# A change to a kernel

A Trainium2 kernel in Tile for eight cores. Each change is traced through the code before it is run; then its result is given, and at the end why.

## The inputs

From the reference program:

~~~python
kernel_name = 'mk_macaron_d1_jaxref_r8_f65872'
~~~

The reference program's inputs, by name, type and shape, before any split over the cores:

~~~text
L0_attn_x: bfloat16 [16, 256, 128]
L0_attn_context: bfloat16 [2, 256, 96]
L0_attn_Wq: bfloat16 [128, 1024]
L0_attn_Wk: bfloat16 [96, 1024]
L0_attn_Wv: bfloat16 [96, 1024]
L0_attn_Wout: bfloat16 [1024, 128]
L0_attn_bout: bfloat16 [128]
L0_ffn_gate_w: bfloat16 [8, 128]
L0_ffn_gate_b: bfloat16 [8]
L0_ffn_expert_bias: bfloat16 [8]
L0_ffn_w1: bfloat16 [8, 128, 512]
L0_ffn_b1: bfloat16 [8, 512]
L0_ffn_w2: bfloat16 [8, 512, 128]
L0_ffn_b2: bfloat16 [8, 128]
~~~

## The kernel

This version passes the check below.

~~~python
from contextlib import ExitStack
from itertools import islice
from concourse import mybir
import concourse.masks as masks
F32 = mybir.dt.float32
BF16 = mybir.dt.bfloat16
I32 = mybir.dt.int32
ALU = mybir.AluOpType
ACT = mybir.ActivationFunctionType
AX = mybir.AxisListType
P = 128
D = 128
NCH = 4
NE = 8
NFF = 4
H = 8
NK = 4
C = 96
LOGIT_SCALE = 1.5 * (128 ** -0.5)
GROUPS = [(0, 1), (2, 3)]
VST = 130
SAFE = (64.0 / 1.5) ** 2
CAP = 96
FLAG = 2
F16 = mybir.dt.float16
GV = 512 + NK * VST
CORES = ("core_a", "core_b", "hbm")
def input_shard_spec():
    return {
        "L0_attn_x": (CORES, None, None),
        "L0_attn_Wq": (None, CORES),
        "L0_attn_Wk": (None, CORES),
        "L0_attn_Wv": (None, CORES),
        "L0_attn_Wout": (CORES, None),
    }
def kernel(tc, ins, outs):
    nc = tc.nc
    g = lambda k: ins[k][tuple(slice(None) for _ in ins[k].shape)]
    out = outs[0]
    with ExitStack() as st:
        cp = st.enter_context(tc.sbuf_pool(name="const", bufs=1))
        wk = st.enter_context(tc.sbuf_pool(name="work", bufs=2))
        ps = st.enter_context(tc.psum_pool(name="ps", bufs=1))
        def big(shape, dt=F32):
            return ps.tile(shape, dt, name="big", tag="big", bufs=4)
        def yt(shape, dt=F32):
            return ps.tile(shape, dt, name="yt", tag="yt", bufs=2)
        def sm(shape, dt=F32):
            return ps.tile(shape, dt, name="sm", tag="sm", bufs=2)
        x_sb = cp.tile([P, NCH, D], BF16, name="x_sb")
        xv = g("L0_attn_x").flatten_outer_dims().rearrange("(p c) d -> p c d", c=NCH)
        nc.sync.dma_start(out=x_sb[:], in_=xv)
        w1s = cp.tile([P, NE, 512], BF16, name="w1s")
        w1 = cp.tile([P, NE, 512], BF16, name="w1")
        w2 = cp.tile([P, NE, NFF, D], BF16, name="w2")
        def load_w1(e, n):
            if e >= 4:
                v = g("L0_ffn_w1")[e:e + n].rearrange("e d f -> d e f")
                nc.sync.dma_start(out=w1s[1:, e:e + n, :], in_=v[1:])
                return
            nc.sync.dma_start(out=w1s[:, e:e + n, :], in_=g("L0_ffn_w1")[e:e + n].rearrange("e d f -> d e f"))
        def load_w0(e, n):
            v = g("L0_ffn_w1")[e:e + n].rearrange("e d f -> d e f")
            nc.sync.dma_start(out=w0r[1:, e - 4:e - 4 + n, :], in_=v[0:1].broadcast_to([P - 1, n, 512]))
        def load_w2(e, n):
            nc.sync.dma_start(out=w2[:, e:e + n], in_=g("L0_ffn_w2")[e:e + n].rearrange("e (p j) d -> p e j d", j=NFF))
        zer = cp.tile([P, P], BF16, name="zer")
        nc.vector.memset(zer[:], 0.0)
        gw = cp.tile([NE, D], BF16, name="gw")
        nc.scalar.dma_start(out=gw[:], in_=g("L0_ffn_gate_w"))
        gb = cp.tile([P, 2, NE], BF16, name="gb")
        ctx_n = cp.tile([P, NK, C], BF16, name="ctx_n")
        idb = cp.tile([P, P], BF16, name="idb")
        masks.make_identity(nc, idb[:])
        b1z = cp.tile([P, 512], BF16, name="b1z")
        nc.vector.memset(b1z[:], 0.0)
        nc.scalar.dma_start(out=b1z[0:NE, :], in_=g("L0_ffn_b1"))
        wv = cp.tile([C, D], BF16, name="wv")
        wo = cp.tile([P, D], BF16, name="wo")
        wkk = cp.tile([C, D], BF16, name="wkk")
        wq = cp.tile([P, D], BF16, name="wq")
        b1r = cp.tile([P, 512], BF16, name="b1r")
        w0r = cp.tile([P, 4, 512], BF16, name="w0r")
        nc.gpsimd.memset(b1r[:].bitcast(F32), 0.0)
        load_w1(0, 2)
        nc.sync.dma_start(out=ctx_n[:], in_=g("L0_attn_context").flatten_outer_dims().rearrange("(p k) c -> p k c", k=NK))
        nc.sync.dma_start(out=wq[:], in_=g("L0_attn_Wq"))
        nc.sync.dma_start(out=wkk[:], in_=g("L0_attn_Wk"))
        nc.sync.dma_start(out=wv[:], in_=g("L0_attn_Wv"))
        load_w1(2, 2)
        nc.sync.dma_start(out=wo[:], in_=g("L0_attn_Wout"))
        nc.sync.dma_start(out=b1r[0:1, :], in_=g("L0_ffn_b1")[3:4, :])
        load_w2(0, 2)
        load_w1(4, 2)
        load_w0(4, 2)
        nc.gpsimd.dma_start(out=gb[:, 0, :], in_=g("L0_ffn_gate_b")[None, :].broadcast_to([P, NE]))
        nc.gpsimd.dma_start(out=gb[:, 1, :], in_=g("L0_ffn_expert_bias")[None, :].broadcast_to([P, NE]))
        tri = cp.tile([P, P], BF16, name="tri")
        ecb = cp.tile([P, NE], BF16, name="ecb")
        iot = cp.tile([P, NE * CAP], F16, name="iot")
        jcol = cp.tile([P, NE], F32, name="jcol")
        idh = cp.tile([P, P], F16, name="idh")
        oneh = cp.tile([P, P], F16, name="oneh")
        frac = cp.tile([CAP, CAP], BF16, name="frac")
        nc.gpsimd.iota(iot[:], pattern=[[1, NE * CAP]], base=0, channel_multiplier=0, allow_small_or_imprecise_dtypes=True)
        masks.make_upper_triangular(nc, tri[:], val=1.0, diag=False)
        nc.gpsimd.iota(jcol[:], pattern=[[CAP, NE]], base=0, channel_multiplier=0, allow_small_or_imprecise_dtypes=True)
        nc.gpsimd.tensor_scalar(ecb[:], jcol[:], 1.0 / P, None, ALU.mult)
        b2 = cp.tile([NE, D], BF16, name="b2")
        b2r = cp.tile([CAP, NE, D], BF16, name="b2r")
        bo = cp.tile([P, D], BF16, name="bo")
        ones = cp.tile([P, P], BF16, name="ones")
        nc.vector.memset(ones[:], 1.0)
        eps = cp.tile([P, 1], F32, name="eps")
        nc.vector.memset(eps[:], 1e-5)
        pre = cp.tile([P, 4], BF16, name="pre")
        nc.scalar.activation(pre[:], ones[:, 0:4], ACT.Sqrt)
        mhalf = cp.tile([P, NCH], F32, name="mhalf")
        nc.vector.memset(mhalf[:], -0.5)
        gv = cp.tile([P, GV], BF16, name="gv")
        rank = cp.tile([P, NCH, NE], F32, name="rank")
        def more_consts():
            nc.gpsimd.tensor_copy(idh[:], idb[:])
            nc.gpsimd.memset(oneh[:], 1.0)
            nc.gpsimd.memset(frac[:], 0.0)
            nc.gpsimd.memset(frac[:64], 1.0 / 64)
            nc.gpsimd.iota(jcol[:], pattern=[[CAP, NE]], base=0, channel_multiplier=1, allow_small_or_imprecise_dtypes=True)
            nc.gpsimd.memset(gv[:, 512:].rearrange("p (k v) -> p k v", v=VST)[:, :, 128:130], 1.0)
        cmax = cp.tile([P, 4], F32, name="cmax")
        csum = cp.tile([P, 4], F32, name="csum")
        lg1 = cp.tile([P, NCH, NE], F32, name="lg1")
        amat = cp.tile([P, P], BF16, name="amat")
        ez = cp.tile([P, 4, P], BF16, name="ez")
        nc.vector.memset(ez[:], 0.0)
        gb32 = cp.tile([P, NE], F32, name="gb32")
        gwT = cp.tile([P, NE], BF16, name="gwT")
        sgw = cp.tile([P, NE], F32, name="sgw")
        every = cp.tile([P, 8, GV], BF16, name="every")
        def fold_mm(e):
            f_p = big([P, 512])
            nc.tensor.matmul(f_p[:], amat[:], w1s[:, e, :], start=True, stop=e >= 3)
            if e < 3:
                nc.tensor.matmul(f_p[:], ez[:, e, :], b1z[:], start=False, stop=True)
            return f_p
        def fold_w1(e, f_p=None):
            if e >= 4:
                nc.vector.tensor_tensor(w1[:, e, :], w1s[:, e, :], w0r[:, e - 4, :], ALU.subtract)
                return
            f_p = f_p or fold_mm(e)
            if e < 2:
                nc.scalar.copy(w1[:, e, :], f_p[:])
            elif e == 2:
                nc.vector.tensor_copy(w1[:, e, :], f_p[:])
            else:
                nc.vector.tensor_tensor(w1[:, e, :], f_p[:], b1r[:], ALU.add)
        micro = []
        def tick():
            if micro and next(micro[0], micro) is micro:
                micro.clear()
        class Phase:
            stats = None
            parts = None
        def norm_stats(S, mv, rs):
            n, cs, x = S.n, S.cs, S.x
            stats = S.stats
            if stats is None:
                stats = wk.tile([P, n, 6], F32, name="stats")
                for i, c in enumerate(cs):
                    nc.vector.bn_stats(stats[:, i, :], x[:, c, :])
            for i, c in enumerate(cs):
                nc.vector.bn_aggr(mv[:, i, :], stats[:, i, :])
            S.mv, S.rs = mv, rs
            ve = wk.tile([P, n], F32, name="ve")
            if S is SA or S is SB:
                nc.scalar.activation(ve[:], mv[:, :, 1], ACT.Sqrt, bias=eps[:])
                return ve
            nc.vector.tensor_scalar(ve[:], mv[:, :, 1], 1e-5, None, ALU.add)
            nc.gpsimd.tensor_tensor(rs, ve[:], mhalf[:, 0:n], ALU.pow)
        def norm_rows(S, one=False, eng=nc.vector):
            n, cs, x, mv, rs = S.n, S.cs, S.x, S.mv, S.rs
            f = 1 if one else 0
            if S.hi is None:
                S.hi = wk.tile([P, n, D], BF16, name="hi")
                if one:
                    nc.gpsimd.memset(S.hi[:, :, 0:1], 1.0)
            for i, c in enumerate(cs):
                eng.tensor_scalar(S.hi[:, i, f:], x[:, c, f:], mv[:, i, 0:1], rs[:, i:i + 1], ALU.subtract, ALU.mult)
        def act_rows(S, nmr):
            for i, c in enumerate(S.cs):
                nc.scalar.activation(S.hi[:, i, 1:], S.x[:, c, 1:], ACT.Identity, bias=nmr[:, i:i + 1], scale=S.rs[:, i:i + 1])
        def norm_T(S):
            n = S.n
            t_p = sm([P, n * P], BF16)
            for i in range(n):
                nc.tensor.transpose(t_p[:, i * P:(i + 1) * P], S.hi[:, i, :], idb[:])
            S.t_p = t_p
        def norm_hiT(S):
            S.hiT = wk.tile([P, S.n * P], BF16, name="hiT")
            nc.vector.tensor_copy(S.hiT[:], S.t_p[:])
        def norm_steps(S, one=False, eng=nc.vector):
            S.hi = None
            mv = wk.tile([P, S.n, 2], F32, name="mv")
            rs = wk.tile([P, S.n], F32, name="rs")
            norm_stats(S, mv, rs[:])
            yield
            norm_rows(S, one=one, eng=eng)
            yield
            norm_T(S)
            norm_hiT(S)
            yield
        def split_x(S, eng):
            x = S.x[:, S.cs[0]:S.cs[-1] + 1, :]
            S.parts = wk.tile([P, 2, S.n, D], BF16, name="parts")
            eng.tensor_copy(S.parts[:, 0], x)
            eng.tensor_tensor(S.parts[:, 1], x, S.parts[:, 0], ALU.subtract)
        def gate_steps(S, low):
            n, cs, x = S.n, S.cs, S.x
            a = slice(cs[0], cs[-1] + 1)
            sh = [P, n, NE]
            T = lambda name, shape=sh, dt=F32: wk.tile(shape, dt, name=f"{name}{n}")
            if low and S.parts is None:
                split_x(S, nc.vector)
            m = 1 + low
            xT = T("xT", [P, m * n * P], BF16)
            for k in range(m):
                t_p = sm([P, n * P], BF16)
                for i, c in enumerate(cs):
                    r = S.parts[:, k, i, :] if low else x[:, c, :]
                    nc.tensor.transpose(t_p[:, i * P:(i + 1) * P], r, idb[:])
                h = slice(k * n * P, (k + 1) * n * P)
                if S is TA or k == 1:
                    nc.vector.tensor_copy(xT[:, h], t_p[:])
                else:
                    nc.scalar.copy(xT[:, h], t_p[:])
                yield
            lg_p = sm(sh)
            for i in range(n):
                for k in range(i, m * n, n):
                    nc.tensor.matmul(lg_p[:, i, :], xT[:, k * P:(k + 1) * P], gwT[:], start=k == i, stop=k + n >= m * n)
            yield
            mv, rs = S.mv, S.rs
            ms = T("ms") if low else S.ms
            if low:
                nc.vector.tensor_tensor(ms[:], sgw[:, None, :].broadcast_to(sh), mv[:, :, 0:1].broadcast_to(sh), ALU.mult)
            l0 = T("l0")
            nc.vector.tensor_tensor(l0[:], lg_p[:], ms[:], ALU.subtract)
            yield
            if low:
                S.lg = T("lg")[:]
            else:
                S.lg = lg1[:, a, :]
            for i in range(n):
                nc.vector.scalar_tensor_tensor(S.lg[:, i, :], l0[:, i, :], rs[:, i:i + 1], gb32[:], ALU.mult, ALU.add)
            yield
            mx = T("mx", [P, n])
            nc.vector.tensor_reduce(mx[:], S.lg, op=ALU.max, axis=AX.X)
            yield
            S.oh = T("oh", sh, BF16)
            nc.vector.tensor_tensor(S.oh[:], S.lg, mx[:, :, None].broadcast_to(sh), ALU.is_ge)
            yield
        def route_steps(S, r):
            n, oh = S.n, S.oh
            sh = [P, n, NE]
            T = lambda name, shape=sh, dt=F32: wk.tile(shape, dt, name=f"{name}{n}")
            pos = sm(sh)
            nc.tensor.matmul(pos[:], ones[:], ecb[:, None, :].broadcast_to(sh), start=True, stop=False)
            nc.tensor.matmul(pos[:, 1::2, :], ones[:], oh[:, 0::2, :], start=False, stop=False)
            nc.tensor.matmul(pos[:], tri[:], oh[:], start=False, stop=True)
            ct = (yt if S is SA or S is SB else sm)([P, n // 2, NE])
            nc.tensor.matmul(ct[:], ones[:], oh[:, 0::2, :], start=True, stop=False)
            nc.tensor.matmul(ct[:], ones[:], oh[:, 1::2, :], start=False, stop=True)
            yield
            p1 = T("p1")
            nc.vector.tensor_tensor(p1[:], pos[:], oh[:], ALU.mult)
            yield
            sl = T("sl", [P, n])
            nc.vector.tensor_reduce(sl[:], p1[:], op=ALU.add, axis=AX.X)
            dg = T("dg", [P, n, P], F16)
            for i in range(n):
                nc.gpsimd.tensor_scalar(dg[:, i, :], idh[:], sl[:, i:i + 1], None, ALU.mult)
            yield
            S.pd = T("pd", [P, n, NE * CAP], BF16)
            for i in range(n):
                nc.vector.tensor_scalar(S.pd[:, i, :], iot[:], sl[:, i:i + 1], None, ALU.is_equal)
                yield
            nc.vector.tensor_reduce(cmax[:, r:r + 1], ct[:], op=ALU.max, axis=AX.XY)
            nc.vector.tensor_reduce(csum[:, r:r + 1], ct[:], op=ALU.add, axis=AX.XY)
            yield
            sr_p = sm([P, n * P])
            nc.tensor.matmul(sr_p[:], oneh[:], dg[:].rearrange("p n t -> p (n t)"), start=True, stop=True)
            sr = T("sr", [P, n * P], F16)
            nc.scalar.copy(sr[:], sr_p[:])
            yield
            S.pc = T("pc", [P, NE, n * P], BF16)
            for e in range(NE):
                nc.vector.tensor_scalar(S.pc[:, e, :], sr[:], jcol[:, e:e + 1], None, ALU.is_equal)
                yield
        class Sparse:
            def __init__(self, R, i0, S, acc, dst, pe_b2=False, last=yt):
                self.bank = last
                self.R, self.i0, self.S, self.acc, self.dst = R, i0, S, acc, dst
                self.pe_b2, self.then = pe_b2, None
                self.xg, self.hs, self.ys, self.c_p = {}, {}, {}, {}
            def disp(self, q):
                xg_p = big([P, 4, CAP])
                for i in range(2):
                    nc.tensor.matmul(xg_p[:].rearrange("p e s -> p (e s)"), self.S.hi[:, i, :], self.R.pd[:, self.i0 + i, q * 4 * CAP:(q + 1) * 4 * CAP], start=i == 0, stop=i == 1)
                xg = self.xg[q] = wk.tile([P, 4, CAP], BF16, name="xg", bufs=4)
                nc.scalar.copy(xg[:], xg_p[:])
            def head(self, e):
                hs = self.hs[e] = wk.tile([P, NFF, CAP], BF16, name="hs", bufs=4)
                h_p = big([P, NFF, CAP])
                for j in range(NFF):
                    nc.tensor.matmul(h_p[:, j, :], w1[:, e, :].rearrange("d (p j) -> d j p", j=NFF)[:, j, :], self.xg[e // 4][:, e % 4, :], start=True, stop=True)
                nc.scalar.activation(hs[:], h_p[:], ACT.Relu)
            def tail(self, e):
                q, k = divmod(e, 2)
                last = q == 3
                if k == 0 or last:
                    self.y_p = (self.bank if last else yt)([P, 2 - last, D])
                y = self.y_p[:CAP, k * (not last), :]
                hs = self.hs.pop(e)
                for j in range(NFF):
                    nc.tensor.matmul(y, hs[:, j, :], w2[:, e, j, :], start=j == 0, stop=j == NFF - 1 and not self.pe_b2)
                if self.pe_b2:
                    nc.tensor.matmul(y, frac[:], b2r[:, e, :], start=False, stop=True)
                if last:
                    if k == 0:
                        self.ys[q] = wk.tile([P, 2, D], BF16, name="ys", bufs=8)
                    o = self.ys[q][:CAP, k, :]
                    if self.pe_b2:
                        nc.scalar.copy(o, y)
                    else:
                        nc.vector.tensor_tensor(o, y, b2r[:CAP, e, :], ALU.add)
                elif k == 1:
                    ys = self.ys[q] = wk.tile([P, 2, D], BF16, name="ys", bufs=8)
                    if self.pe_b2:
                        nc.scalar.copy(ys[:CAP], self.y_p[:CAP])
                        return
                    nc.vector.tensor_tensor(ys[:CAP], self.y_p[:CAP], b2r[:CAP, q * 2:(q + 1) * 2, :], ALU.add)
            def comb_part(self, i, e0, e1):
                if e0 == 0:
                    self.c_p[i] = big([P, D])
                t = self.i0 + i
                for e in range(e0, e1):
                    nc.tensor.matmul(self.c_p[i][:], self.R.pc[:CAP, e, t * P:(t + 1) * P], self.ys[e // 2][:CAP, e % 2, :], start=e == 0, stop=e == NE - 1)
                if e1 == NE:
                    self.comb_out(i)
            def comb(self, i):
                self.comb_part(i, 0, NE)
            def comb_both(self):
                for e0, e1 in ((0, 6), (6, NE)):
                    for i in range(2):
                        self.comb_part(i, e0, e1)
            def comb_out(self, i):
                c_p = self.c_p.pop(i)
                c = self.S.cs[i]
                nc.vector.scalar_tensor_tensor(self.dst(i), c_p[:], 0.5, self.S.x[:, c, :], ALU.mult, ALU.add)
                A = self.then
                if A is not None:
                    if i == 0:
                        A.stats = wk.tile([P, A.n, 6], F32, name="stats")
                    nc.vector.bn_stats(A.stats[:, i, :], self.dst(i))
        def ffn_setup(x, cs):
            S = Phase()
            S.x, S.cs, S.n = x, cs, len(cs)
            return S
        def onehot_T(S):
            N = S.n * P
            ot_p = sm([NE, N], BF16)
            for i in range(S.n):
                nc.tensor.transpose(ot_p[:, i * P:(i + 1) * P], S.ohb[:, i, :], idb[:])
            S.ohT = wk.tile([NE, N], BF16, name="ohT")
            nc.scalar.copy(S.ohT[:], ot_p[:])
        def add_b2(S, acc, first):
            b_p = sm([P, S.n, D])
            for i in range(S.n):
                nc.tensor.matmul(b_p[:, i, :], S.ohT[:, i * P:(i + 1) * P], b2[:], start=True, stop=True)
            if len(first) == S.n:
                a = slice(S.cs[0], S.cs[-1] + 1)
                nc.vector.tensor_tensor(acc[:, a, :], acc[:, a, :], b_p[:], ALU.add)
                return
            for i, c in enumerate(S.cs):
                src = acc if i in first else S.x
                nc.vector.tensor_tensor(acc[:, c, :], src[:, c, :], b_p[:, i, :], ALU.add)
        def ffn_main(S, acc, idx, dst=None, first=False, bias=(3, 5)):
            n = len(idx)
            N = n * P
            per = 512 // N
            tok = slice(idx[0] * P, (idx[-1] + 1) * P)
            def head(e):
                hs = wk.tile([P, NFF, N], BF16, name=f"hs{n}", bufs=3 if n > 1 else 4)
                for jj in range(0, NFF, per):
                    h_p = big([P, per, N])
                    for j in range(jj, jj + per):
                        nc.tensor.matmul(h_p[:, j - jj, :], w1[:, e, :].rearrange("d (p j) -> d j p", j=NFF)[:, j, :], S.hiT[:, tok], start=True, stop=True)
                    nc.scalar.activation(hs[:, jj:jj + per, :], h_p[:], ACT.Relu)
                return hs
            def tail(e, hs):
                y_p = yt([P, n, D])
                for i in range(n):
                    for j in range(NFF):
                        nc.tensor.matmul(y_p[:, i, :], hs[:, j, i * P:(i + 1) * P], w2[:, e, j, :], start=(j == 0), stop=(j == NFF - 1))
                for i, k in enumerate(idx):
                    c = S.cs[k]
                    src = S.x if first and e == 0 else acc
                    to = dst[:, i * D:(i + 1) * D] if (dst is not None and e == NE - 1) else acc[:, c, :]
                    nc.vector.scalar_tensor_tensor(to, y_p[:, i, :], S.ohh[:, k, e:e + 1], src[:, c, :], ALU.mult, ALU.add)
                if first and e == bias[0]:
                    onehot_T(S)
                if first and e == bias[1]:
                    add_b2(S, acc, idx)
            return head, tail
        def attn_phase(x, cs, acc):
            S = Phase()
            S.x, S.cs, S.n, S.acc = x, cs, len(cs), acc
            n, N = S.n, S.n * P
            def pro():
                a = slice(cs[0], cs[-1] + 1)
                yield from norm_steps(S, eng=nc.vector if cs[0] == 0 else nc.gpsimd)
                nc.gpsimd.tensor_tensor(acc[:, a, :], x[:, a, :], bo[:, None, :].broadcast_to([P, n, D]), ALU.add)
                yield
            def head(h):
                ex = wk.tile([P, NK, N], BF16, name="ex", bufs=3)
                for kk in range(0, NK, 2):
                    s_p = big([P, 2, N])
                    for k in (kk, kk + 1):
                        nc.tensor.matmul(s_p[:, k - kk, :], every[:, h, k * P:(k + 1) * P], S.hiT[:], start=True, stop=True)
                    nc.scalar.activation(ex[:, kk:kk + 2, :], s_p[:], ACT.Exp, scale=LOGIT_SCALE)
                return ex
            def tail(h, ex):
                o_p = yt([P, n, 256])
                for i in range(n):
                    for k in range(NK):
                        nc.tensor.matmul(o_p[:, i, 0:129], ex[:, k, i * P:(i + 1) * P], every[:, h, 512 + k * VST:512 + k * VST + 129], start=(k == 0), stop=(k == NK - 1))
                yield
                tick()
                rc = wk.tile([P, n, 1], F32, name="rc")
                nc.vector.reciprocal(rc[:], o_p[:, :, 128:129])
                tick()
                for i, c in enumerate(cs):
                    nc.vector.scalar_tensor_tensor(acc[:, c, :], o_p[:, i, 0:128], rc[:, i, :], acc[:, c, :], ALU.mult, ALU.add)
                    tick()
            return pro(), (head, tail), S
        safe = cp.tile([P, 1], F32, name="safe")
        ctxT = cp.tile([C, NK * P], BF16, name="ctxT")
        wT = cp.tile([P, P + 2 * C], BF16, name="wT")
        qv = cp.tile([C, 2, P], BF16, name="qv")
        sq = cp.tile([P, 512], BF16, name="sq")
        def prep():
            t_p = sm([C, NK, P], BF16)
            for k in range(NK):
                nc.tensor.transpose(t_p[:, k, :], ctx_n[:, k, :], idb[:])
            nc.scalar.copy(ctxT[:], t_p[:].rearrange("c k p -> c (k p)"))
            yield
            t_p = big([P, P + 2 * C], BF16)
            nc.tensor.transpose(t_p[:, 0:P], wq[:], idb[:])
            nc.tensor.transpose(t_p[:, P:P + C], wkk[:], idb[:C, :C])
            nc.tensor.transpose(t_p[:, P + C:], wv[:], idb[:C, :C])
            yield
            nc.vector.tensor_copy(wT[:], t_p[:])
            yield
            m_p = sm([C, 2, P])
            nc.tensor.matmul(m_p[:, 0, :], wT[:, P:P + C], wT[:, 0:P], start=True, stop=True)
            nc.tensor.matmul(m_p[:, 1, :], wT[:, P + C:], wo[:], start=True, stop=True)
            nc.vector.tensor_copy(qv[:], m_p[:])
            yield
            gg_p = big([P, 512])
            nc.tensor.matmul(gg_p[:], qv[:, 0, :], ctxT[:], start=True, stop=True)
            nc.scalar.copy(gv[:, 0:512], gg_p[:])
            vo_p = big([P, NK, D])
            for k in range(NK):
                nc.tensor.matmul(vo_p[:, k, :], ctxT[:, k * P:(k + 1) * P], qv[:, 1, :], start=True, stop=True)
            nc.scalar.copy(gv[:, 512:].rearrange("p (k v) -> p k v", v=VST)[:, :, 0:128], vo_p[:])
            yield
            with tc.collective(replica_groups=[list(range(8))], shared_outs=[every[:]], sems=1) as cc:
                (recv,) = cc.sems
                cc.remote_dma_broadcast_einops(every[:], gv[:], remote_sem=recv, repeat="R p f -> S p R f")
                yield
                cc.wait_inc(recv, 16, acquire=[every[:]])
            yield
            nc.gpsimd.tensor_tensor(sq[:], gv[:, 0:512], gv[:, 0:512], ALU.mult)
            yield
            n_p = big([P, 512])
            nc.tensor.matmul(n_p[:], ones[:], sq[:], start=True, stop=True)
            nm = cp.tile([P, 1], F32, name="nm")
            nc.vector.tensor_reduce(nm[:], n_p[:], op=ALU.max, axis=AX.X)
            nc.vector.tensor_scalar(safe[:], nm[:], SAFE, None, ALU.is_le)
            yield
        NG = len(GROUPS)
        x1 = [cp.tile([P, NCH, D], F32, name=f"x1_{i}") for i in range(NG)]
        x2 = [cp.tile([P, NCH, D], F32, name=f"x2_{i}") for i in range(NG)]
        x3 = [cp.tile([P, NCH, D], F32, name=f"x3_{i}") for i in range(NG)]
        mine = [cp.tile([P, 2 * D + FLAG * (i == 0)], BF16, name=f"mine_{i}") for i in range(NG)]
        fulls = [cp.tile([P, 8, 2 * D + FLAG * (i == 0)], BF16, name=f"full_{i}") for i in range(NG)]
        PARTS = [(0, slice(0, P))] + [(1, slice(q, q + P // 4)) for q in range(0, P, P // 4)]
        SA, SB = (ffn_setup(x_sb, cs) for cs in GROUPS)
        TA, TB = (ffn_setup(x2[i], cs) for i, cs in enumerate(GROUPS))
        attn = [attn_phase(x1[i], cs, x2[i]) for i, cs in enumerate(GROUPS)]
        def out_rows(c):
            return mine[c // 2][:, c % 2 * D:(c % 2 + 1) * D]
        F1 = [Sparse(S, 0, S, x1[i], lambda j, i=i: x1[i][:, 2 * i + j, :]) for i, S in enumerate((SA, SB))]
        F2 = [Sparse(S, 0, S, x3[i], lambda j, i=i: out_rows(2 * i + j), i == 0, (yt, sm)[i]) for i, S in enumerate((TA, TB))]
        F1[0].then = attn[0][2]
        def sparse_pro(S, r):
            S.hi = None
            mv = wk.tile([P, S.n, 2], F32, name="mv")
            rs = wk.tile([P, S.n], F32, name="rs")
            gate = gate_steps(S, True)
            split_x(S, nc.gpsimd)
            norm_stats(S, mv, rs[:])
            norm_rows(S, one=True, eng=nc.gpsimd)
            yield
            yield from gate
            yield from route_steps(S, r)
        def advance(gen, k=1):
            for _ in range(k):
                if next(gen, StopIteration) is StopIteration:
                    return
        def exhaust(gen):
            for _ in gen:
                pass
        def chain(*gs):
            for x in gs:
                yield from x
        E = mybir.EngineType
        wup = yt([P, P])
        def warm(k):
            for _ in range(k):
                nc.tensor.matmul(wup[:], zer[:], zer[:], start=True, stop=True)
        pr = prep()
        mv4 = cp.tile([P, NCH, 2], F32, name="mv4")
        rs4 = cp.tile([P, NCH], F32, name="rs4")
        for i, S in enumerate((SA, SB)):
            S.mv, S.rs = mv4[:, 2 * i:2 * i + 2, :], rs4[:, 2 * i:2 * i + 2]
        for S in (SA, SB):
            S.hi = wk.tile([P, S.n, D], BF16, name="hi")
            nc.vector.memset(S.hi[:, :, 0:1], 1.0)
        def late_loads():
            nc.gpsimd.memset(w0r[0:1].bitcast(F32), 0.0)
            load_w2(2, 2)
            load_w1(6, 2)
            nc.sync.dma_start(out=b2r[:], in_=g("L0_ffn_b2")[None, :, :].broadcast_to([CAP, NE, D]))
            load_w0(6, 2)
            load_w2(4, 2)
            load_w2(6, 2)
            nc.sync.dma_start(out=b2[:], in_=g("L0_ffn_b2"))
            nc.sync.dma_start(out=bo[:], in_=g("L0_attn_bout")[None, :].broadcast_to([P, D]))
        nmr = cp.tile([P, NCH], F32, name="nmr")
        route = [route_steps(S, i) for i, S in enumerate((SA, SB))]
        def top1(S, gate, consts):
            j = S.cs[0]
            ve = norm_stats(S, S.mv, S.rs)
            yield
            consts()
            S.ms = wk.tile([P, 2, NE], F32, name="ms2")
            nc.vector.tensor_tensor(S.ms[:], sgw[:, None, :].broadcast_to([P, 2, NE]), S.mv[:, :, 0:1].broadcast_to([P, 2, NE]), ALU.mult)
            next(gate)
            yield
            nc.vector.reciprocal(S.rs, ve[:])
            yield
            nm = nmr[:, j:j + 2]
            nc.vector.scalar_tensor_tensor(nm, S.mv[:, :, 0], -1.0, S.rs, ALU.mult, ALU.mult)
            yield
            next(gate)
            yield
            yield from gate
        def start():
            late_loads()
            nc.vector.tensor_copy(amat[:], idb[:])
            nc.vector.tensor_copy(ez[:, :, 0], idb[:, 0:4])
            nc.vector.memset(amat[0:1, :], -1.0)
            nc.vector.memset(amat[0:1, 0:1], 0.0)
            warm(20)
            g_p = yt([P, NE], BF16)
            nc.tensor.transpose(g_p[:], gw[:], idb[:NE, :NE])
            nc.scalar.copy(gwT[:], g_p[:])
            gates = [gate_steps(S, False) for S in (SA, SB)]
            s_p = yt([P, NE])
            def consts_a():
                nc.vector.tensor_copy(sgw[:], s_p[:])
            def consts_b():
                nc.vector.tensor_tensor(gb32[:], gb[:, 0, :], gb[:, 1, :], ALU.add)
            ta, tb = (top1(S, gate, f) for S, gate, f in zip((SA, SB), gates, (consts_a, consts_b)))
            next(gates[0])
            next(ta)
            next(gates[1])
            nc.tensor.matmul(s_p[:], ones[:], gwT[:], start=True, stop=True)
            next(tb)
            nc.gpsimd.dma_start(out=w1s[0:1, 4:, :], in_=g("L0_ffn_b1")[None, 4:NE, :])
            warm(2)
            next(ta)
            warm(4)
            advance(ta, 3)
            act_rows(SA, nmr[:, 0:2])
            next(tb)
            fold_w1(0)
            next(ta)
            next(tb)
            next(ta)
            next(tb)
            next(ta)
            next(tb)
            norm_rows(SB, one=True, eng=nc.gpsimd)
            more_consts()
            nc.gpsimd.iota(rank[:], pattern=[[0, NCH], [-1, NE]], base=NE, channel_multiplier=0, allow_small_or_imprecise_dtypes=True)
            ra, rb = route
            next(ra)
            next(tb)
            next(ra)
            next(tb)
            next(ra)
            next(tb)
            next(pr)
            fold_w1(1)
            next(pr)
            advance(ra, 2)
            F1[0].disp(0)
            F1[0].disp(1)
            next(pr)
            next(pr)
            fold_w1(2)
            next(rb)
            advance(rb, 2)
        fills = {}
        def at(u, gen, k=1):
            fills.setdefault(u, []).append((gen, k))
        def once(f, *a):
            f(*a)
            yield
        pending = []
        def run(u):
            for gen, k in fills.get(u, ()):
                advance(gen, k)
        pending = []
        def drain():
            t, a = pending.pop(0)
            exhaust(t(*a) or ())
        def flush():
            while pending:
                drain()
        def unit(name, lag, head, tail, k):
            r = head(k)
            pending.append((tail, (k,) if r is None else (k, r)))
            rest = None
            while len(pending) > lag:
                t, a = pending[0]
                rest = t(*a) if r is not None else None
                if rest is None:
                    break
                pending.pop(0)
                next(rest)
            run(f"{name}{k}m")
            if rest is not None:
                exhaust(rest)
            while len(pending) > lag:
                t, a = pending.pop(0)
                t(*a)
            while micro:
                tick()
            run(f"{name}{k}")
        def ffn_units(F, name, lag=2):
            for e in range(NE):
                unit(name, lag, F.head, F.tail, e)
        def attn_units(m, name):
            for h in range(H):
                unit(name, 1, *m, h)
        pros = [a[0] for a in attn]
        rt = [sparse_pro(S, 2 + i) for i, S in enumerate((TA, TB))]
        for u, e in ((0, 3), (1, 4), (2, 5), (3, 6), (4, 7)):
            at(f"F1A{u}", once(fold_w1, e))
        at("F1A0", route[0])
        at("F1A0", pr)
        at("F1A1", route[1], 3)
        at("F1A2", pr)
        ra, rb = route
        at("F1A3", ra, 4)
        at("F1A5", ra, 5)
        at("F1A6", rb, 1)
        for e in (0, 1, 3, 4):
            at(f"F1B{e}", rb, 2)
        for e in (0, 1):
            at(f"F1A{6 + e}", once(F1[1].disp, e))
        at("F1B2m", once(nc.scalar.activation, pre[:], ones[:, 0:4], ACT.Exp))
        for c in (0, 1):
            at("F1B2m", once(F1[0].comb, c))
        at("F1B2m", pros[0])
        at("F1B2m", pr)
        at("F1B5m", pros[0])
        at("F1B7", pros[0])
        at("F1B.", pros[0], 9)
        at("F1B.", pr)
        for c in (0, 1):
            at(f"AA{c}", once(F1[1].comb, c))
        for u in (2, 3, 6, 6):
            at(f"AA{u}", pros[1])
        at("AA4", pr, 9)
        def short(gen, k):
            micro.append(islice(gen, k))
            yield
        def weave(*gens):
            gens = list(gens)
            while gens:
                for x in list(gens):
                    if next(x, gens) is gens:
                        gens.remove(x)
            yield
        a, b = rt
        at("AB0", a)
        at("AB2m", a, 2)
        at("AB3m", a)
        at("AB3m", short(a, 4))
        at("AB5m", a)
        at("AB5m", short(a, 4))
        at("AB6m", a)
        for q in (0, 1):
            at("AB7m", once(F2[0].disp, q))
        at("AB7m", a)
        at("AB.", b)
        at("F2A2", a, 4)
        at("F2A4", b)
        at("F2A5m", b)
        at("F2A5m", a, 2)
        at("F2A6m", b, 5)
        for _ in range(2):
            at("F2A7", once(drain))
        at("F2A7", b, 5)
        at("F2A7", a, 2)
        for c in (0, 1):
            at("F2A.", once(F2[0].comb_part, c, 0, 6))
            at("F2A.", once(F2[1].disp, c))
        at("F2A.", b, 2)
        for c in (0, 1):
            at("F2A.", once(F2[0].comb_part, c, 6, NE))
        def flag():
            m = cp.tile([P, 1], F32, name="cmx")
            nc.vector.tensor_reduce(m[:], cmax[:], op=ALU.max, axis=AX.X)
            t = cp.tile([P, 1], F32, name="ctot")
            nc.vector.tensor_reduce(t[:], csum[:], op=ALU.add, axis=AX.X)
            nc.vector.tensor_scalar(t[:], t[:], 4.0 * 256, safe[:], ALU.is_equal, ALU.mult)
            nc.vector.tensor_scalar(mine[0][:, 2 * D:], m[:].broadcast_to([P, FLAG]), CAP + 0.5, t[:], ALU.is_le, ALU.mult)
            yield
        at("F2A.", flag())
        at("F2A.", b, 4)
        for u in (1, 2, 3, 4):
            at(f"F2B{u}", b)
        with tc.manual_schedule(engines={E.PE, E.DVE, E.Activation, E.Pool}):
            start()
            ffn_units(F1[0], "F1A")
            ffn_units(F1[1], "F1B")
            flush()
            run("F1B.")
            attn_units(attn[0][1], "AA")
            attn_units(attn[1][1], "AB")
            flush()
            run("AB.")
            ffn_units(F2[0], "F2A", 3)
            flush()
            run("F2A.")
            ffn_units(F2[1], "F2B", 3)
            flush()
            F2[1].comb_both()
        ov = out[:, :, :].flatten_outer_dims().rearrange("(r p c) d -> p r c d", r=8, p=P)
        def send():
            with tc.collective(replica_groups=[list(range(8))], shared_outs=[f[:] for f in fulls], sems=len(PARTS)) as cc:
                for sem, (i, ps_) in zip(cc.sems, PARTS):
                    cc.remote_dma_broadcast_einops(fulls[i][ps_], mine[i][ps_], remote_sem=sem, repeat="R p f -> S p R f")
                for sem, (i, ps_) in zip(cc.sems, PARTS):
                    cc.wait_inc(sem, 16, acquire=[fulls[i][ps_]])
            for j, (i, ps_) in enumerate(PARTS):
                (nc.sync if j % 2 == 0 else nc.scalar).dma_start(out=ov[ps_, :, 2 * i:2 * i + 2, :], in_=fulls[i][ps_, :, 0:2 * D].rearrange("p r (c d) -> p r c d", d=D))
        send()
        def attention_with_max(x, cs, acc):
            S = Phase()
            S.x, S.cs, S.n = x, cs, len(cs)
            for _ in norm_steps(S):
                pass
            a = slice(cs[0], cs[-1] + 1)
            nc.gpsimd.tensor_tensor(acc[:, a, :], x[:, a, :], bo[:, None, :].broadcast_to([P, S.n, D]), ALU.add)
            for h in range(H):
                for i, c in enumerate(cs):
                    s_p = big([P, 512])
                    nc.tensor.matmul(s_p[:], S.hiT[:, i * P:(i + 1) * P], every[:, h, 0:512], start=True, stop=True)
                    mx = wk.tile([P, 1], F32, name="amx")
                    nc.vector.tensor_reduce(mx[:], s_p[:], op=ALU.max, axis=AX.X)
                    nb = wk.tile([P, 1], F32, name="anb")
                    nc.vector.tensor_scalar(nb[:], mx[:], -LOGIT_SCALE, None, ALU.mult)
                    ex = wk.tile([P, 512], BF16, name="aex")
                    sums = wk.tile([P, 1], F32, name="asum")
                    nc.scalar.activation(ex[:], s_p[:], ACT.Exp, bias=nb[:], scale=LOGIT_SCALE, accum_out=sums[:])
                    t_p = sm([P, NK, P], BF16)
                    for k in range(NK):
                        nc.tensor.transpose(t_p[:, k, :], ex[:, k * P:(k + 1) * P], idb[:])
                    eT = wk.tile([P, NK, P], BF16, name="aeT")
                    nc.vector.tensor_copy(eT[:], t_p[:])
                    o_p = yt([P, D])
                    for k in range(NK):
                        nc.tensor.matmul(o_p[:], eT[:, k, :], every[:, h, 512 + k * VST:512 + k * VST + 128], start=(k == 0), stop=(k == NK - 1))
                    rc = wk.tile([P, 1], F32, name="arc")
                    nc.vector.reciprocal(rc[:], sums[:])
                    nc.vector.scalar_tensor_tensor(acc[:, c, :], o_p[:], rc[:], acc[:, c, :], ALU.mult, ALU.add)
        def gate_rows(S, lg):
            n = S.n
            T = lambda name, shape, dt=F32: wk.tile(shape, dt, name=f"{name}f")
            mx, wm = T("mx", [P, n]), T("wm", [P, n])
            nc.vector.tensor_reduce(mx[:], lg, op=ALU.max, axis=AX.X)
            wr = T("wr", [P, n, NE])
            for i in range(n):
                nc.vector.scalar_tensor_tensor(wr[:, i, :], lg[:, i, :], mx[:, i:i + 1], rank[:, i, :], ALU.is_ge, ALU.mult)
            nc.vector.tensor_reduce(wm[:], wr[:], op=ALU.max, axis=AX.X)
            S.ohh, S.ohb = T("ohh", [P, n, NE]), T("ohb", [P, n, NE], BF16)
            for i in range(n):
                nc.vector.tensor_scalar(S.ohh[:, i, :], wr[:, i, :], wm[:, i:i + 1], 0.5, ALU.is_equal, ALU.mult)
            nc.vector.tensor_copy(S.ohb[:], S.ohh[:])
        okm = cp.tile([P, 1], F32, name="okm")
        nc.vector.tensor_reduce(okm[:], fulls[0][:, :, 2 * D], op=ALU.min, axis=AX.X)
        okv = cp.tile([P, 1], I32, name="okv")
        nc.vector.tensor_copy(okv[:], okm[:])
        ok = nc.values_load(okv[0:1, 0:1], min_val=0, max_val=1, skip_runtime_bounds_check_because="the result of comparisons")
        with tc.If(ok == 0, preferred_fallthrough_block=False):
            for i, cs in enumerate(GROUPS):
                S = (SA, SB)[i]
                S.hi = None
                norm_rows(S, one=True)
                norm_T(S)
                norm_hiT(S)
                gate_rows(S, lg1[:, cs[0]:cs[-1] + 1, :])
                head, tail = ffn_main(S, x1[i], (0, 1), first=True)
                for e in range(NE):
                    tail(e, head(e))
                attention_with_max(x1[i], cs, x2[i])
                S = ffn_setup(x2[i], cs)
                for _ in norm_steps(S, one=True):
                    pass
                for _ in gate_steps(S, True):
                    pass
                gate_rows(S, S.lg)
                head, tail = ffn_main(S, x3[i], (0, 1), dst=mine[i], first=True)
                for e in range(NE):
                    tail(e, head(e))
            send()
~~~

## The check

Each version is built for the chip and then run in the instruction-level simulator with its race detector on. The run must end, and the outputs must be finite and agree with the reference within bounds. A version can fail by a data race, a semaphore race, a deadlock, NaN or inf, wrong values, a read of memory that it has not written, or a refusal by the build. The simulator fills memory that was never written with NaN and refuses most reads of bytes that still belong to an earlier tile. Tile gives a tile its slot at its first write; tiles of one tag take their slots in the order in which the code first writes them, while other ready work may be reordered; a deadlock over slots is found when the kernel is built.

## Change 1, to the kernel above

~~~diff
--- before.py
+++ after.py
@@ -68,7 +68,11 @@
         nc.vector.memset(zer[:], 0.0)
         gw = cp.tile([NE, D], BF16, name="gw")
         nc.scalar.dma_start(out=gw[:], in_=g("L0_ffn_gate_w"))
+        pre = cp.tile([P, 4], BF16, name="pre")
+        nc.scalar.activation(pre[:], zer[:, 0:4], ACT.Sqrt)
         gb = cp.tile([P, 2, NE], BF16, name="gb")
+        nc.gpsimd.dma_start(out=gb[:, 0, :], in_=g("L0_ffn_gate_b")[None, :].broadcast_to([P, NE]))
+        nc.gpsimd.dma_start(out=gb[:, 1, :], in_=g("L0_ffn_expert_bias")[None, :].broadcast_to([P, NE]))
         ctx_n = cp.tile([P, NK, C], BF16, name="ctx_n")
         idb = cp.tile([P, P], BF16, name="idb")
         masks.make_identity(nc, idb[:])
@@ -93,8 +97,6 @@
         load_w2(0, 2)
         load_w1(4, 2)
         load_w0(4, 2)
-        nc.gpsimd.dma_start(out=gb[:, 0, :], in_=g("L0_ffn_gate_b")[None, :].broadcast_to([P, NE]))
-        nc.gpsimd.dma_start(out=gb[:, 1, :], in_=g("L0_ffn_expert_bias")[None, :].broadcast_to([P, NE]))
         tri = cp.tile([P, P], BF16, name="tri")
         ecb = cp.tile([P, NE], BF16, name="ecb")
         iot = cp.tile([P, NE * CAP], F16, name="iot")
@@ -113,8 +115,6 @@
         nc.vector.memset(ones[:], 1.0)
         eps = cp.tile([P, 1], F32, name="eps")
         nc.vector.memset(eps[:], 1e-5)
-        pre = cp.tile([P, 4], BF16, name="pre")
-        nc.scalar.activation(pre[:], ones[:, 0:4], ACT.Sqrt)
         mhalf = cp.tile([P, NCH], F32, name="mhalf")
         nc.vector.memset(mhalf[:], -0.5)
         gv = cp.tile([P, GV], BF16, name="gv")
@@ -160,6 +160,10 @@
         class Phase:
             stats = None
             parts = None
+        def bn(S, i):
+            if i == 0:
+                S.stats = wk.tile([P, S.n, 6], F32, name="stats")
+            nc.vector.bn_stats(S.stats[:, i, :], S.x[:, S.cs[i], :])
         def norm_stats(S, mv, rs):
             n, cs, x = S.n, S.cs, S.x
             stats = S.stats
@@ -358,9 +362,7 @@
                 nc.vector.scalar_tensor_tensor(self.dst(i), c_p[:], 0.5, self.S.x[:, c, :], ALU.mult, ALU.add)
                 A = self.then
                 if A is not None:
-                    if i == 0:
-                        A.stats = wk.tile([P, A.n, 6], F32, name="stats")
-                    nc.vector.bn_stats(A.stats[:, i, :], self.dst(i))
+                    bn(A, i)
         def ffn_setup(x, cs):
             S = Phase()
             S.x, S.cs, S.n = x, cs, len(cs)
@@ -581,36 +583,35 @@
                 nc.vector.tensor_copy(sgw[:], s_p[:])
             def consts_b():
                 nc.vector.tensor_tensor(gb32[:], gb[:, 0, :], gb[:, 1, :], ALU.add)
-            ta, tb = (top1(S, gate, f) for S, gate, f in zip((SA, SB), gates, (consts_a, consts_b)))
+            ta, tb = (top1(S, gate, f) for S, gate, f in zip((SA, SB), gates, (consts_a, lambda: None)))
             next(gates[0])
             next(ta)
             next(gates[1])
             nc.tensor.matmul(s_p[:], ones[:], gwT[:], start=True, stop=True)
-            next(tb)
             nc.gpsimd.dma_start(out=w1s[0:1, 4:, :], in_=g("L0_ffn_b1")[None, 4:NE, :])
             warm(2)
             next(ta)
             warm(4)
+            next(ta)
+            consts_b()
             advance(ta, 3)
             act_rows(SA, nmr[:, 0:2])
+            fold_w1(0)
+            bn(SB, 0)
+            next(ta)
+            bn(SB, 1)
+            next(ta)
+            ra, rb = route
             next(tb)
-            fold_w1(0)
-            next(ta)
-            next(tb)
-            next(ta)
-            next(tb)
-            next(ta)
-            next(tb)
-            norm_rows(SB, one=True, eng=nc.gpsimd)
-            more_consts()
-            nc.gpsimd.iota(rank[:], pattern=[[0, NCH], [-1, NE]], base=NE, channel_multiplier=0, allow_small_or_imprecise_dtypes=True)
-            ra, rb = route
             next(ra)
             next(tb)
             next(ra)
             next(tb)
             next(ra)
             next(tb)
+            norm_rows(SB, one=True, eng=nc.gpsimd)
+            more_consts()
+            nc.gpsimd.iota(rank[:], pattern=[[0, NCH], [-1, NE]], base=NE, channel_multiplier=0, allow_small_or_imprecise_dtypes=True)
             next(pr)
             fold_w1(1)
             next(pr)
@@ -620,6 +621,7 @@
             next(pr)
             next(pr)
             fold_w1(2)
+            exhaust(tb)
             next(rb)
             advance(rb, 2)
         fills = {}
~~~

### Trace

1. The diff, in order.
- Hunk 1: `pre` and its Sqrt move up and now read `zer[:, 0:4]`. The two Pool-queue DMAs into `gb` move up.
- Hunks 2 and 3: the old copies of those lines go.
- Hunk 4: a new helper `bn(S, i)` takes tag "stats" and writes `S.stats`.
- Hunk 5: `comb_out` calls `bn(A, i)`.
- Hunk 6, in `start()`: `consts_b` is called directly. The stages of `ta`, `tb`, `ra` and the call `more_consts()` are re-ordered. This touches PSUM tags `sm`, `yt`, `big`, and `gb32`, `idh`, `rank`, `hi`.
- Hunk 7: `exhaust(tb)` comes before `next(rb)`.

2. `pre`. The reader is `nc.scalar.activation(pre[:], zer[:, 0:4], ACT.Sqrt)`. Does anything write `zer` first? `nc.vector.memset(zer[:], 0.0)` covers all 128 columns just above, and the square root of 0 is 0. The later Exp into `pre` still reads `ones`, set before the schedule block. Closed.

3. `gb`. The tile is created on the line above the two DMAs, and they fill `gb[:, 0, :]` and `gb[:, 1, :]` in full. The reader is `consts_b`, far later, so Tile orders it after both. Closed.

4. `bn` in `comb_out`. The old source was `self.dst(i)` = `x1[0][:, 0 + j, :]`. The new one is `S.x[:, S.cs[i], :]` with `A.x = x1[0]` and `cs = (0, 1)`, so i=0 gives chunk 0 and i=1 gives chunk 1. The bytes are the same, and the preceding `scalar_tensor_tensor` writes them. The tile is again `[P, 2, 6]` under name "stats". For SB, `bn(SB, 0)` and `bn(SB, 1)` read `x_sb` chunks 2 and 3, and `norm_stats` then finds `S.stats` set and runs only `bn_aggr`. `SB.stats` stays set, but the fallback calls `norm_rows` on SB without `norm_stats`, so nothing stale is used.

5. Stages of `top1`: s1 statistics; s2 `consts`, `ms`, gate g2; s3 reciprocal; s4 `nm`; s5 gate g3 (`l0`); s6 g4 (reads `gb32`); s7 g5; s8 g6 (`oh`). Gate g1 is called from outside.
 - `ta` now: s1; s2 after `warm(2)`; s3 after `warm(4)`; then `consts_b()`; `advance(ta, 3)` gives s4, s5, s6; two more nexts give s7 and s8.
 - Is `gb32` written before g4 of SA? `consts_b()` stands before the advance. Yes.
 - `act_rows` needs `nmr`, written in s4. Closed.
 - `SA.oh` is written in s8, before the first `next(ra)`. Closed.

6. `tb` now: s1 before the first `next(ra)`, then s2, s3, s4 after the first, second and third. `norm_rows(SB, ...)` needs `mv` (s1) and `rs` (s3), both earlier. `exhaust(tb)` runs s5 to s8, so `SB.oh` exists before `next(rb)`. `sgw` comes from `consts_a` in s2 of `ta`. Closed.

7. PSUM tag `sm`, two slots. In writing order: t_p A, t_p B, lg_p A, pos A, lg_p B, prep t_p, m_p, pos B. Does `lg_p B`, now held until `exhaust(tb)`, starve the others?
 - lg_p A was released by `l0` in s5 of `ta`, so lg_p B takes that slot.
 - pos A is released by `p1` in the second `next(ra)`, so prep t_p and then m_p pass through that one slot, each copied out in its own step.
 - pos B comes after `l0` of SB has freed the other.
 Every release stands earlier in the queues than the claim. No cycle here.

8. PSUM tag `yt`, two slots: `wup`, `g_p`, `s_p`, ct A, ct B. `wup` ends with `warm(4)`, `s_p` with `consts_a`. ct A and ct B are read by the `cmax` steps hung on F1A0 and F1A1, and the first `tail` comes in unit e=2. `ra` receives 3 + 2 = 5 nexts in `start` and `rb` receives 3, the counts of the version before. No cycle.

9. The `ra` steps against `more_consts()`. Stages of `route_steps`: r1 `pos`, `ct`; r2 `p1`; r3 `sl`, then

 `nc.gpsimd.tensor_scalar(dg[:, i, :], idh[:], sl[:, i:i + 1], None, ALU.mult)`

 for i = 0, 1, followed by `yield`. The third `next(ra)` therefore emits both `dg` instructions. Who writes `idh` before them?
 - `idh = cp.tile([P, P], F16, name="idh")` only declares it.
 - The sole write is `nc.gpsimd.tensor_copy(idh[:], idb[:])` inside `more_consts()`.
 - Before the change, `more_consts()` stood above `ra, rb = route`, ahead of all nexts on `ra`.
 - Now the order is `next(ra)`, `next(tb)`, `next(ra)`, `next(tb)`, `next(ra)`, `next(tb)`, `norm_rows(SB, ...)`, `more_consts()`.

 Both instructions are on Pool, and Pool is among the engines of `tc.manual_schedule`, so the code order holds. Tile's dependency tracking makes the later copy a write after the read; it cannot feed the earlier read. The two `dg` instructions read 128 × 128 fp16 elements of `idh` that nothing has written.

10. Other outputs of `more_consts()`. `oneh` is first read in the `sr_p` matmul, the step after r6, which `ra` does not reach in `start`. `jcol` with multiplier 1 is read in the `pc` steps, later still. `gv[:, 512:]` ones are needed at the broadcast in prep, after the four `next(pr)` calls here. `frac` is used in F2. `rank` is used only in the fallback. Only `idh` is overtaken.

11. Weighing. The `idh` read comes before its only write on every schedule, with fixed order on one queue, and no other tile or DMA fills that constant. Were the bytes to pass, the fill of NaN would spread through `dg` to `sr`, but the read itself is met first, whether the refusal appears as the tile has no contents yet or in the simulator. The slot questions and the moved DMAs close. The forecast is a read of unwritten memory at the first `dg` instruction of SA.

Verdict before the run: it reads memory that it has not written, or goes out of bounds (chance of passing: 3 in 100).

### Result

The version read memory that it had not written, or went out of bounds.

~~~text
concourse.bass_interp.WorkerFailure: Worker process crashed during simulation: 1 (exit code 1), 2 (exit code 1), 3 (exit code 1), 4 (exit code 1), 5 (exit code 1), 6 (exit code 1), 7 (exit code 1), 8 (exit code 1)
Worker 1 raised RuntimeError: Attempt to read data for sbuf tensor idh_148 (id: 27) accessed memory that's uninitialized
(The other workers' errors are in this exception's `raised`, and on stderr.)
~~~

## Trying a fix

Step 9 found this fault. The message's idh_148 is the `idh` tile, read uninitialized by the `dg` instructions of the third `next(ra)`; all workers, 1 to 8, crashed. The copy alone must precede that step, so the rest of `more_consts()` can stay late.

~~~diff
--- before.py
+++ after.py
@@ -121,5 +121,4 @@
         rank = cp.tile([P, NCH, NE], F32, name="rank")
         def more_consts():
-            nc.gpsimd.tensor_copy(idh[:], idb[:])
             nc.gpsimd.memset(oneh[:], 1.0)
             nc.gpsimd.memset(frac[:], 0.0)
@@ -602,4 +601,5 @@
             bn(SB, 1)
             next(ta)
+            nc.gpsimd.tensor_copy(idh[:], idb[:])
             ra, rb = route
             next(tb)
~~~

The copy fills all of `idh` from `idb` on Pool before any `next(ra)`, so both `dg` instructions read written bytes; no tile or count is added. The other constants are read later than `more_consts()`. The risk is a fault that the first one hid. No slot cycle is expected and a pass is likely. Chance of passing: 90 in 100.

The patched version passed the check.

The run confirms that writing `idh` ahead of the first `next(ra)` is enough in the simulator; the patched version was not run on a chip. The two edits are one move, so the patch cures the fault. It keeps the late `more_consts()`, the moved loads and the new stage order. It gives up only the late place of one Pool copy, which now stands ahead of SA's `dg` and SB's `norm_rows`. No other constant needs the same mend.

## Why change 1 failed

The rule comes from the check as described, and the message bears it out for `idh`: most reads of bytes never written are refused, and this one is. Tile's dependency tracking follows the code order, so a write placed after a read of the same bytes can only wait for that read and never feed it.

Before the change, the call of `more_consts()` above `ra, rb = route` protected these lines.

A chip would be harmed: it runs the same Pool order, so `dg`, then `sr` and `pc` of SA, would be built from whatever bytes the tile held (not run).

The trace in hindsight. The forecast before the first run was right. Step 9 decided it, by finding the sole writer of `idh` and counting the nexts on `ra` before it.

Step 7's "Every release stands earlier in the queues than the claim" holds on a recount: m_p, the seventh `sm` tile, reuses prep t_p's slot, and prep t_p is copied by `nc.scalar.copy(ctxT[:], ...)` before m_p. pos B is written after both the copy of m_p into `qv` and lg_p B's release `l0` in `exhaust(tb)`.

The patched version keeps the moved `gb` loads, `bn` and the `tb` order, so its pass settles the doubts of steps 2 to 6 in the simulator, on the paths that ran; the slot questions of steps 7 and 8 are settled when the kernel is built.

To carry over. When generator steps are moved ahead of a helper that fills constants, list every tile the helper writes and find the first step that reads each, counting the `next` calls up to it.
